# A change to a kernel

A Trainium2 kernel in raw Bass. Each change is traced through the code before it is run; then its result is given, and at the end why.

## The inputs

From the reference program:

~~~python
kernel_name = 'mk_xattn_ffn_d2_seqx_r4_8f97bb'
~~~

The reference program's inputs, by name, type and shape:

~~~text
x: float32 [32, 128, 256]
ctx_1024: float32 [32, 128, 256]
itok_BxS2_0_31: int32 [32, 128]
mask_BxS2_ff1: float32 [32, 128]
L0_xattn_Wq: float32 [256, 256]
L0_xattn_bq: float32 [256]
L0_xattn_Wk: float32 [256, 256]
L0_xattn_bk: float32 [256]
L0_xattn_Wv: float32 [256, 256]
L0_xattn_bv: float32 [256]
L0_xattn_Wo: float32 [256, 256]
L0_xattn_bo: float32 [256]
L0_ffn_router_w: float32 [8, 256]
L0_ffn_w1: float32 [8, 1024, 256]
L0_ffn_w2: float32 [8, 256, 1024]
L0_ffn_expert_scale: float32 [8]
L1_xattn_Wq_c: float32 [256, 256]
L1_xattn_bq_c: float32 [256]
L1_xattn_Wk_s: float32 [256, 256]
L1_xattn_bk_s: float32 [256]
L1_xattn_Wv_s: float32 [256, 256]
L1_xattn_bv_s: float32 [256]
L1_xattn_Wq_s: float32 [256, 256]
L1_xattn_bq_s: float32 [256]
L1_xattn_Wk_c: float32 [256, 256]
L1_xattn_bk_c: float32 [256]
L1_xattn_Wv_c: float32 [256, 256]
L1_xattn_bv_c: float32 [256]
L1_xattn_Wg: float32 [256, 512]
L1_xattn_bg: float32 [256]
L1_ffn_Wg: float32 [256, 8]
L1_ffn_bg: float32 [8]
L1_ffn_W1: float32 [8, 256, 1024]
L1_ffn_W2: float32 [8, 256, 1024]
L1_ffn_W3: float32 [8, 1024, 256]
~~~

## The kernel

This version passes the check below. Parts that the changes do not touch are left out, as marked.

~~~python
from contextlib import ExitStack
import concourse.bass as bass
import concourse.mybir as mybir
ALU = mybir.AluOpType
ACT = mybir.ActivationFunctionType
AX = mybir.AxisListType
F32, F16, I32, U32 = mybir.dt.float32, mybir.dt.float16, mybir.dt.int32, mybir.dt.uint32
P = 128
NB = 32
D = 256
DC = D // P
HEADS, HD = 16, 16
GH = 4
NG = HEADS // GH
E = 8
F = 1024
FC = F // P
# ... lines 18 to 25 left out
CAP = int(T / E * 1.25)
SPARE1 = E * CAP
# ... lines 28 to 33 stand in the diff
def cols(ap, n):
    return ap.unsqueeze(2).to_broadcast([ap.shape[0], ap.shape[1], n])
def build(nc, a, out):
    with ExitStack() as ctx:
# ... lines 38 to 40 left out
        def region(at, size):
            end = [map_begin + at, map_begin + at + size]
            def place(name, shape, dt=F32):
                n = 2 if dt == F16 else 4
# ... lines 45 to 53 left out
        def sem(name):
            s = nc.alloc_semaphore(name=name)
            owned.append(s)
            return s
        psem = sem
# ... lines 59 to 66 left out
        ident16 = sb("ident16", [P, P], F16)
        tri16 = sb("tri16", [P, P], F16)
        ones16 = sb("ones16", [P, P], F16)
# ... lines 70 to 75 left out
        ctxT = sb("ctxT", [P, 2, DC, P])
# ... lines 77 to 79 left out
        psum = ctx.enter_context(nc.psum_tensor("psum", [P, 8, 512], F32))
# ... lines 81 to 91 left out
        ghot = sb("ghot", [P, 2, 8, E])
        tokens = sb("tokens", [P, NB], I32)
# ... lines 94 to 99 stand in the diff
            return (t[b:b + 1, :] if isinstance(b, int) else t[bass.ds(b, 1), :]).to_broadcast([P, t.shape[1]])
        def chunk(t, b):
            t = t[b:b + 1] if isinstance(b, int) else t[bass.ds(b, 1)]
            return t.rearrange("a p f -> (a p) f")
        def ctx_tile(b):
            t = a["ctxT"][b:b + 1] if isinstance(b, int) else a["ctxT"][bass.ds(b, 1)]
            return t.rearrange("a p c t -> (a p) c t")
# ... lines 107 to 109 left out
        def due(v):
            return not isinstance(v, int) or v > 0
# ... lines 112 to 117 left out
        def load_sems(name):
            return [sem(f"{name}_p{i}") for i in range(2)]
        def loads(b, p, m=1):
            return 16 * m + (b - p) * 8 * m
        arena = region(SHARED, WEIGHTS)("arena", [P, E * CH0 * 2 * F], F16)
# ... lines 123 to 126 left out
        a_left, a_cleared = sem("a_left"), sem("a_cleared")
        scat = [sem(f"a_scat{i}") for i in range(4)]
        x3_st, row_st = load_sems("x3_st"), sem("row_st")
# ... lines 130 to 135 left out
        bm, consts = beside("c_bm", [P, 2, DC]), beside("c_consts", [P, 6])
        f_ld, turn_done, turn_out, col_done, col_out, fold_done, fold_out = sem("f_load"), *(psem(f"f_{n}") for n in (
# ... lines 138 to 144 stand in the diff
            if k == 0:
                pe.wait_ge(f_ld, 16 * (len(WN) + len(BN)))
# ... lines 147 to 151 left out
        def turn_act(act, k):
            act.wait_ge(turn_done, k + 1)
            act.activation(flat(score_w[WN[k]]), psum[:, 3 + k, :], ACT.Copy).then_inc(turn_out, 1)
        def fold_pe(pe):
            w = score_w
            def column(at, wt, bias):
                for k in range(DC):
                    for o in range(DC):
                        pe.matmul(psum[:, 2, at + k:at + k + 1], wt[:, o, k * P:(k + 1) * P], bias[:, o:o + 1], start=(o == 0), stop=(o == DC - 1))
# ... lines 161 to 164 left out
            def product(wq, wk, bank):
                for k in range(DC):
                    for o in range(DC):
                        i = pe.matmul(psum[:, bank, k * D:(k + 1) * D], wq[:, o, k * P:(k + 1) * P], wk[:, o, :], start=(o == 0), stop=(o == DC - 1))
# ... lines 169 to 179 left out
        def fold_act(act):
            act.wait_ge(col_done, 1)
            act.activation(bm[:, :, :].rearrange("p d c -> p (d c)"), psum[:, 2, 0:4], ACT.Copy, scale=SC)
            act.activation(consts[:, :], psum[:, 2, 4:10], ACT.Copy, scale=SC).then_inc(col_out, 1)
            for k, t in enumerate((mc, ms)):
                act.wait_ge(fold_done, k + 1)
                act.activation(flat(t), psum[:, 3 + k, :], ACT.Copy).then_inc(fold_out, 1)
        def first_attention():
            work = region(SHARED + WEIGHTS, A_WORK)
            stage = work("stage", [P, 2, F])
            def sa(name, shape, dt=F32):
# ... lines 191 to 197 stand in the diff
            msel = sa("msel", [P, HB, P], F16)
            RB = 2
# ... lines 200 to 206 left out
            dsum, made_code = brief("dsum", [NB, P]), brief("made_code", [NB, 2, NC, P], F16)
            code = sa("code", [P, 2, 2, RB * P], F16)
            codes_d = nc.dram_tensor("dram_codes", (2, NC, NB, P), F16, kind="Internal").ap()
# ... lines 210 to 215 left out
            kT = sa("kT", [P, 2, DC, P])
            v32 = sa("v32", [P, 3, HEADS, 2 * HD])
# ... lines 218 to 220 left out
            mexp = sa("mexp", [P, P], F16)
            mT = sa("mT", [P, P], F16)
            cneg = sa("cneg", [P, 2, HEADS])
            n17 = sa("n17", [P, HEADS, HD + 1])
            rden = sa("rden", [P, HEADS])
# ... lines 226 to 231 left out
            ghots16 = sa("ghots16", [P, RG, E], F16)
# ... lines 233 to 236 left out
            kv_const, q_const, a_const = sem("kv_const"), sem("q_const"), sem("a_const")
            made, ident_ready, fill_ready, sel_steps, sel_ready, qb_ready = (psem(n) for n in (
                "made", "ident_ready", "fill_ready", "sel_steps", "sel_ready", "qb_ready"))
# ... lines 240 to 246 stand in the diff
                "n1_steps", "n1_stat", "n1_rstd", "xn_ready", "xt_done", "xnT_ready"))
            n2_steps, n2_stat, n2_rstd, xn2_ready, x2t_done, x2T_ready = (psem(n) for n in (
                "n2_steps", "n2_stat", "n2_rstd", "xn2_ready", "x2t_done", "x2T_ready"))
            q_done, kv_done, q_ready, k_ready, v_ready = (psem(n) for n in ("q_done", "kv_done", "q_ready", "k_ready", "v_ready"))
            mask_ready, neg_steps, neg_ready = (psem(n) for n in ("mask_ready", "neg_steps", "neg_ready"))
            s_done = [psem(f"s_done{i}") for i in range(NR)]
            st_done = [psem(f"st_done{i}") for i in range(NR)]
            exp_done = [psem(f"exp_done{i}") for i in range(NR)]
            max_steps, m_ready, mt_done, mT_ready, c_ready = (psem(n) for n in ("max_steps", "m_ready", "mt_done", "mT_ready", "c_ready"))
            pv_done = [psem(f"pv_done{i}") for i in range(4)]
            pvT_ready, back_done = psem("pvT_ready"), psem("back_done")
            u_done, comb_steps, att_ready, ot_done, oT_ready = (psem(n) for n in (
                "u_done", "comb_steps", "att_ready", "ot_done", "oT_ready"))
            out_done, res_ready, x1_ready = psem("out_done"), psem("res_ready"), psem("x1_ready")
            lg_done, top_steps, top_done, hot_steps, hot_ready = (psem(n) for n in ("lg_done", "top_steps", "top_done", "hot_steps", "hot_ready"))
            cnt_done, cnt_read, slot_steps, slot_ready, slots_kept = (psem(n) for n in (
                "cnt_done", "cnt_read", "slot_steps", "slot_ready", "slots_kept"))
            d8_ready, e8_ready, prob_ready, sec_ready, w_steps, w_ready = (psem(n) for n in (
# ... lines 265 to 270 left out
            for g, (first, n) in enumerate(GROUPS):
                for j in range(n):
                    group_of[first + j] = (g, j, n)
            def inside(b):
                return 0 <= b < NB
# ... lines 276 to 292 left out
            def nth(b):
                return 16 * (b // 2 + 1)
            def a_sync(sp):
                def load_x(b):
                    if inside(b):
                        if due(b - 3):
                            sp.wait_ge(xn_ready, b - 3)
                        if due(b - 7):
                            sp.wait_ge(x1_ready, b - 7)
# ... lines 302 to 310 stand in the diff
                            sp.wait_ge(mask_ready, RB * (g - 1))
                            sp.wait_ge(st_done[NR - 1], RB * (g - 1))
                        sp.dma_start(tokr[:, g % 2, :], tokf_d[RB * g:RB * (g + 1), :].rearrange("b p -> (b p)").partition_broadcast(P)
                                     ).then_inc(mask_ld[g % 2], 16)
                        for r in range(NR):
                            sp.dma_start(code[32 * r:32 * r + NC, g % 2, :, :], codes_d[:, :, RB * g:RB * (g + 1), :].rearrange("l i b t -> i l (b t)")
                                         ).then_inc(code_ld[g % 2], 16)
                def load_stage(b):
# ... lines 319 to 324 stand in the diff
                        sp.wait_ge(x1_ready, b + 1)
                        sp.dma_start(tile(x1, b), xnew[:, b % 2, :]).then_inc(x1_st[b % 2], 16)
# ... lines 327 to 333 left out
                load_ctx(0)
# ... lines 335 to 340 left out
                load_ctx(1)
# ... lines 342 to 345 left out
                    sp.dma_start(d[at:at + 1, :], zrow[0:1, :]).then_inc(s_const, 16)
                for t, n in ((ids[0], 2 * (SPARE0 + P)), (ids[1], 2 * SPARE1)):
# ... lines 348 to 355 stand in the diff
                    if 8 <= b < 8 + len(BN):
                        sp.dma_start(score_b[:, b - 8, :], a[f"L1_{BN[b - 8]}"]).then_inc(f_ld, 16)
                    if 8 <= b < 8 + len(WN) - 1:
                        load_score(WN[b - 8])
                    if b == NB:
# ... lines 361 to 367 stand in the diff
                        load_stage(b + 1)
                    store(b - 2)
                    store_n(b - 3)
                sp.wait_ge(s_const, 64)
                for p in range(2):
                    sp.wait_ge(x1_st[p], nth(NB - 2 + p))
                    sp.wait_ge(xs_st[p], nth(NB - 2 + p))
                sp.sem_inc(a_left, 1)
            def a_pool(pool):
# ... lines 377 to 398 left out
                pool.memset(v32[:, :, :, HD + 1:2 * HD], 0.0)
                pool.memset(v32[:, :, :, HD:HD + 1], 1.0)
# ... lines 401 to 427 left out
                def mask(b):
                    if inside(b):
                        p = (b // RB) % 2
                        seg = slice(b % RB * P, (b % RB + 1) * P)
                        pool.wait_ge(mask_ld[p], 16 * (b // (2 * RB) + 1))
                        pool.wait_ge(col_ready, 1)
                        if due(b - 2):
# ... lines 435 to 440 stand in the diff
                        pool.tensor_tensor(x8[:, b % 8, :], x8[:, b % 8, :], bob[:, :], ALU.add).then_inc(res_ready, 1)
                def scatter(b, k):
# ... lines 443 to 457 left out
                for b in range(NB):
# ... lines 459 to 474 stand in the diff
                        mask(b + 1)
                    add_bias(b - 1)
                    if inside(b) and b in turn:
                        pool.wait_ge(st_done[NR - 1], b + 1)
# ... lines 479 to 489 stand in the diff
                act.dma_start(wo[:, :, :], a["L0_Wo"]).then_inc(a_const, 16)
# ... lines 491 to 494 left out
                def normalise_x(b):
                    if inside(b):
                        act.wait_ge(n1_rstd, 3 * b + 3)
                        act.wait_ge(x_ld[b % 4], 16 * (b // 4 + 1))
                        if due(b):
                            act.wait_ge(xt_done, b)
                        act.activation(xn[:, :], x8[:, b % 8, :], ACT.Identity, bias=rstd1[:, b % 2, 1:2],
                                       scale=rstd1[:, b % 2, 0:1]).then_inc(xn_ready, 1)
                def xnT_out(b):
                    if inside(b):
# ... lines 505 to 507 left out
                        act.activation(xnT[:, :, :].rearrange("p c t -> p (c t)"), psum[:, 0, 0:D], ACT.Copy).then_inc(xnT_ready, 1)
                def q_out(b):
                    if inside(b):
# ... lines 511 to 515 left out
                        for c in range(DC):
                            for e in range(2):
                                i = act.activation(qeo[:, b % 2, c, e, :], psum[:, 0, c * P:(c + 1) * P], ACT.Identity,
                                                   bias=qbias[:, c, e:e + 1], scale=qscale[:, e:e + 1])
                        i.then_inc(q_ready, 1)
                def k_out(b):
                    if inside(b):
                        act.wait_ge(kv_done, b + 1)
                        if b == 0:
                            act.wait_ge(kv_const, 48)
# ... lines 526 to 538 stand in the diff
                        act.activation(mT[:, :], psum[:, SB, 0:P // 2].bitcast(F16), ACT.Copy).then_inc(mT_ready, 1)
                def cexp(b):
                    if inside(b):
# ... lines 542 to 545 left out
                        act.activation(cneg[:, b % 2, :].rearrange("p (c r e) -> p r c e", c=DC, r=NR), m, ACT.Exp, scale=-1.0,
                                       bias=negrow[:, b % 3, 0:1]).then_inc(c_ready, 1)
                def expo(b, r):
                    if inside(b):
# ... lines 550 to 555 left out
                        act.activation(pT[:, r, :, :].rearrange("p j q -> p (j q)"), psum[:, SB + r, :], ACT.Exp,
                                       bias=amc[:, b:b + 1]).then_inc(exp_done[r], 1)
                def pvT_out(b):
                    if inside(b):
# ... lines 560 to 563 left out
                        act.activation(oT[:, :, :].rearrange("p t q -> p (t q)"), psum[:, 7, :], ACT.Copy).then_inc(pvT_ready, 1)
                def oT_out(b):
                    if inside(b):
# ... lines 567 to 569 left out
                        act.activation(attT[:, :, :].rearrange("p c t -> p (c t)"), psum[:, 7, 0:D], ACT.Copy).then_inc(oT_ready, 1)
                def high(b):
                    if inside(b):
                        act.wait_ge(stage_ld[b % 2], nth(b))
                        act.activation(piece(arena, b, 0), stage[:, b % 2, :], ACT.Copy, scale=W_SCALE).then_inc(stage_hi, 1)
                def normalise_x1(b):
                    if inside(b):
# ... lines 577 to 579 left out
                        if due(b - 1):
                            act.wait_ge(xs_st[p], nth(b - 2))
                            act.wait_ge(x2t_done, b - 1)
                        act.activation(xn2[:, p, :], xnew[:, p, :], ACT.Identity, bias=rstd2[:, p, 1:2],
                                       scale=rstd2[:, p, 0:1]).then_inc(xn2_ready, 1)
                def x2T_out(b):
                    if inside(b):
# ... lines 587 to 589 left out
                        act.activation(xn2T[:, :, :].rearrange("p c t -> p (c t)"), psum[:, 1, 0:D], ACT.Copy).then_inc(x2T_ready, 1)
# ... lines 591 to 596 left out
                def second_exp(g):
                    n = WGROUPS[g][1]
                    act.wait_ge(prob_ready, g + 1)
# ... lines 600 to 605 stand in the diff
                    q_out(b + 1)
                    pvT_out(b - 1)
# ... lines 608 to 612 left out
                    expo(b, 0)
                    expo(b, 1)
# ... lines 615 to 621 stand in the diff
                        turn_act(act, b - NB + 1)
                    if weights_of(b - 3) is not None:
# ... lines 624 to 626 left out
            def a_pe(pe):
# ... lines 628 to 637 left out
                def scores(b):
                    if inside(b):
# ... lines 640 to 647 left out
                        for c in range(DC):
                            for e in range(2):
                                for r in range(NR):
                                    g = slice(32 * r, 32 * r + 32)
                                    j = 2 * c + e
                                    i = pe.matmul(psum[:, SB + r, j * P:(j + 1) * P], qeo[g, p, c, e, :], kT[g, p, c, :],
# ... lines 654 to 656 left out
                def transpose_m(b):
                    if inside(b):
                        pe.wait_ge(m_ready, b + 1)
                        pe.transpose(psum[:, SB, 0:P // 2].bitcast(F16), mexp[:, :], ident16[:, :]).then_inc(mt_done, 1)
                def scores_t(b):
                    if inside(b):
# ... lines 663 to 673 left out
                        for c in range(DC):
                            for r in range(NR):
                                g = slice(32 * r, 32 * r + 32)
                                i = pe.matmul(psum[:, SB + r, 2 * c * P:(2 * c + 2) * P], kT[g, p, c, :],
# ... lines 678 to 680 left out
                def values(b):
                    if inside(b):
                        for r in range(NR):
                            pe.wait_ge(exp_done[r], b + 1)
                        pe.wait_ge(v_ready, b + 1)
                        for h in range(HEADS):
                            c, r, e, t, j = h // 8, (h % 8) // 2, h % 2, h // 4, h % 4
                            i = pe.matmul(psum[32 * j:32 * j + 32, 7, t * P:(t + 1) * P], v32[:, b % 3, h, :], pT[:, r, 2 * c + e, :],
# ... lines 689 to 697 left out
                def unseen(b):
                    if inside(b):
# ... lines 700 to 705 left out
                        pe.matmul(psum[:, 2, 0:HEADS * (HD + 1)].rearrange("p (h d) -> p h d", h=HEADS), other[:, b % 3, :], v32[:, b % 3, :, 0:HD + 1],
# ... lines 707 to 715 left out
                def project_q(b):
                    if inside(b):
# ... lines 718 to 720 left out
                        for o in range(DC):
                            for c in range(DC):
                                i = pe.matmul(psum[:, 0, o * P:(o + 1) * P], wq[:, c, o * P:(o + 1) * P], xnT[:, c, :],
                                              start=(c == 0), stop=(c == DC - 1))
# ... lines 725 to 733 stand in the diff
                        if due(b - 4):
                            pe.wait_ge(x2T_ready, b - 4)
# ... lines 736 to 747 stand in the diff
                        pe.wait_ge(att_ready, b + 1)
                        for c in range(DC):
                            i = pe.transpose(psum[:, 7, c * P:(c + 1) * P], att[:, c * P:(c + 1) * P], ident[:, :])
                        i.then_inc(ot_done, 1)
                def project_o(b):
                    if inside(b):
                        pe.wait_ge(oT_ready, b + 1)
                        for c in range(DC):
                            i = pe.matmul(psum[:, 2, 0:D], attT[:, c, :], wo[:, c, :], start=(c == 0), stop=(c == DC - 1))
                        i.then_inc(out_done, 1)
                def transpose_x1(b):
                    if inside(b):
                        pe.wait_ge(xn2_ready, b + 1)
                        if b + 5 <= NB:
                            pe.wait_ge(k_ready, b + 5)
                            pe.wait_ge(v_ready, b + 5)
# ... lines 764 to 796 left out
                def values_bias():
                    pe.wait_ge(a_const, 96)
                    pe.wait_ge(col_ready, 1)
                    for c in range(DC):
                        i = pe.matmul(psum[:, 2, 0:D], bvc[:, c:c + 1].to_broadcast([P, P]), wo[:, c, :], start=(c == 0), stop=(c == DC - 1))
# ... lines 802 to 825 left out
            def a_dve(dve, tables):
# ... lines 827 to 834 left out
                def stats1(b):
                    if inside(b):
                        dve.wait_ge(x_ld[b % 4], 16 * (b // 4 + 1))
# ... lines 838 to 844 left out
                def residual(b):
                    if inside(b):
# ... lines 847 to 849 left out
                        if due(b - 1):
                            dve.wait_ge(x1_st[p], nth(b - 2))
# ... lines 852 to 884 left out
                def combine(b):
                    if inside(b):
# ... lines 887 to 892 left out
                        dve.tensor_tensor(n17[:, :, :], psum[:, 2, 0:n].rearrange("p (h d) -> p h d", h=HEADS),
                                          cols(cneg[:, b % 2, :], HD + 1), ALU.mult).then_inc(comb_steps, 1)
                        dve.wait_ge(comb_steps, 3 * b + 1)
                        dve.tensor_tensor(n17[:, :, :], n17[:, :, :], psum[:, 7, :].rearrange("p (h d) -> p h d", h=HEADS)[:, :, 0:HD + 1], ALU.add).then_inc(comb_steps, 1)
                        dve.wait_ge(comb_steps, 3 * b + 2)
                        dve.reciprocal(rden[:, :], n17[:, :, HD:HD + 1].rearrange("p h a -> p (h a)")).then_inc(comb_steps, 1)
                        dve.wait_ge(comb_steps, 3 * b + 3)
                        dve.tensor_tensor(att[:, :].rearrange("p (h d) -> p h d", h=HEADS), n17[:, :, 0:HD],
                                          cols(rden[:, :], HD), ALU.mult).then_inc(att_ready, 1)
                def low(b):
                    if inside(b):
                        dve.wait_ge(stage_hi, b + 1)
                        dve.scalar_tensor_tensor(out=piece(arena, b, 1), in0=stage[:, b % 2, :], scalar=W_SCALE,
                                                 in1=piece(arena, b, 0), op0=ALU.mult, op1=ALU.subtract).then_inc(stage_lo, 1)
# ... lines 907 to 920 left out
                def hots(g):
# ... lines 922 to 929 left out
                    dve.tensor_tensor(gd8[:, at:to, :], gtop[:, at:to, :], gtop[:, at:to, 0:1].to_broadcast([P, n, 8]), ALU.subtract).then_inc(d8_ready, 1)
# ... lines 931 to 961 left out
                def probability(g):
# ... lines 963 to 972 left out
                    dve.scalar_tensor_tensor(out=gz[:, 2, 0:n], in0=ge8[:, 0:n, 1:2].rearrange("p j a -> p (j a)"), scalar=1.0, in1=gz[:, 1, 0:n],
                                             op0=ALU.subtract, op1=ALU.mult).then_inc(prob_ready, 1)
# ... lines 975 to 990 left out
                                      gw[:, 0:n, :].rearrange("p j k -> p (j k)"), ALU.mult).then_inc(w_ready, 1)
# ... lines 992 to 997 stand in the diff
                dve.tensor_scalar(amc[:, :], psum[:, 2, NB:2 * NB], -NEG, NEG, ALU.mult, ALU.add).then_inc(col_ready, 1)
# ... lines 999 to 1054 left out
        def first_experts():
            work = region(SHARED + WEIGHTS, STAGED + 41 * 1024)
            stage = work("b_tables", [P, 2, F])
            def sa(name, shape, dt=F32):
                return work("b_" + name, shape, dt)
            flat = stage[:, :, :].rearrange("p a f -> p (a f)")
            more = flat[:, 0:E * NB].rearrange("p (e k) -> p e k", e=E)
            big, hotj = (flat[:, i * N_B * E:(i + 1) * N_B * E].rearrange("p (j e) -> p j e", e=E) for i in range(2))
            ygt = flat[:, 0:2 * NB * E].rearrange("p (k e) -> p k e", e=E)
            nblk, bend, bend2, base, lim = (flat[:, 2 * N_B * E + i * E:2 * N_B * E + (i + 1) * E] for i in range(5))
# ... lines 1065 to 1075 left out
            t_steps, t_ready = psem("t_steps"), psem("t_ready")
            tsteps = Steps(0, 0)
            FIRST = 8
            g_ld, i_ld = [sem(f"b_gather{i}") for i in range(NX)], [sem(f"b_ids{i}") for i in range(NX)]
            xT_ld = [sem(f"b_xT{i}") for i in range(NT)]
            hT_ld, y_st = load_sems("b_hT"), load_sems("b_store")
            hT_high, xT_high = sem("b_hT_high"), sem("b_xT_high")
            xhi_ready, xlo_ready, up_done, silu_done, hi_done, lo_done, down_done, y_ready = (psem(f"b_{n}") for n in (
                "xhi", "xlo", "up", "silu", "hi", "lo", "down", "y"))
            def nth(j, n=2):
                return 16 * (j // n + 1)
            def inside(j):
                return 0 <= j < N_B
            def b_pool(pool, clear, scaled):
                def load_ids(j):
                    if inside(j):
                        if j == FIRST:
                            pool.wait_ge(t_ready, 2)
                        if due(j - NX + 1):
                            pool.wait_ge(g_ld[j % NX], nth(j - NX, NX))
                        pool.indirect_dma_start(gi[:, j % NX, :], None, ids[0], bass.IndirectOffsetOnAxis(ap=ypos[:, j:j + 1], axis=0)
                                                ).then_inc(i_ld[j % NX], 16)
                def gather(j):
                    if inside(j):
# ... lines 1100 to 1102 left out
                        pool.wait_ge(i_ld[j % NX], nth(j, NX))
# ... lines 1104 to 1116 left out
                for p in range(2):
                    pool.wait_ge(y_st[p], nth(N_B - 2 + (N_B + p) % 2))
            def tables(dve):
# ... lines 1120 to 1131 left out
                dve.tensor_tensor(nblk[:, :], bend[:, :], nblk[:, :], ALU.subtract).then_inc(t_steps, 1)
# ... lines 1133 to 1138 left out
            def of_blocks(dve, lo, hi):
# ... lines 1140 to 1153 left out
                dve.scalar_tensor_tensor(out=aj[:, r], in0=aj[:, r], scalar=float(SPARE0), in1=used[:, r], op0=ALU.subtract, op1=ALU.mult).then_inc(t_steps, 1)
# ... lines 1155 to 1157 left out
            def of_slots(dve):
# ... lines 1159 to 1161 left out
                dve.tensor_tensor(lim[:, 1:E], base[:, 1:E], base[:, 0:E - 1], ALU.subtract).then_inc(t_steps, 1)
# ... lines 1163 to 1171 left out
                dve.tensor_tensor(sl, sl, ysl[:, :], ALU.subtract).then_inc(t_steps, 1)
                dve.wait_ge(t_steps, k.next())
            def b_dve(dve):
                def low_x(j):
                    if inside(j):
                        p = j % NT
                        dve.wait_ge(xhi_ready, j + 1)
                        dve.scalar_tensor_tensor(out=x16[:, p, 1, :], in0=xg[:, j % NX, :], scalar=X_SCALE, in1=x16[:, p, 0, :],
                                                 op0=ALU.mult, op1=ALU.subtract).then_inc(xlo_ready, 1)
                def low_h(j):
                    if inside(j):
                        p = j % 2
                        dve.wait_ge(hi_done, j + 1)
                        dve.scalar_tensor_tensor(out=h16[:, p, 1, :], in0=hid[:, p, :], scalar=H_SCALE, in1=h16[:, p, 0, :],
                                                 op0=ALU.mult, op1=ALU.subtract).then_inc(lo_done, 1)
# ... lines 1187 to 1192 left out
            def b_act(act, load_weights):
                def high_x(j):
                    if inside(j):
                        p = j % NT
                        act.wait_ge(g_ld[j % NX], nth(j, NX))
                        if due(j - NT + 1):
                            act.wait_ge(xT_ld[p], nth(j - NT, NT))
                        if j == NT:
                            act.wait_ge(xT_high, 16)
                        act.activation(x16[:, p, 0, :], xg[:, j % NX, :], ACT.Copy, scale=X_SCALE).then_inc(xhi_ready, 1)
                def silu(j):
                    if inside(j):
# ... lines 1205 to 1207 left out
                        for half in range(2):
                            act.wait_ge(up_done, 2 * j + half + 1)
                            act.activation(hid[:, p, half * 512:(half + 1) * 512], psum[:, 1 + 2 * p + half, :], ACT.Silu,
                                           scale=1.0 / (X_SCALE * W_SCALE)).then_inc(silu_done, 1)
                        act.wait_ge(silu_done, 2 * j + 2)
                        if due(j - 1):
                            act.wait_ge(hT_ld[p], nth(j - 2))
                        if j == 2:
                            act.wait_ge(hT_high, 16)
                        act.activation(h16[:, p, 0, :], hid[:, p, :], ACT.Copy, scale=H_SCALE).then_inc(hi_done, 1)
                def y_out(j):
                    if inside(j):
                        p = j % 2
                        act.wait_ge(down_done, j + 1)
                        if due(j - 1):
                            act.wait_ge(y_st[p], nth(j - 2))
                        act.activation(ys[:, p, :], psum[:, 6 + p, 0:D], ACT.Copy, scale=1.0 / (H_SCALE * W_SCALE)).then_inc(y_ready, 1)
# ... lines 1225 to 1231 left out
            def b_pe(pe):
# ... lines 1233 to 1236 left out
                def up(j):
                    if inside(j):
# ... lines 1239 to 1244 left out
                        else:
                            pe.wait_ge(xT_ld[j % NT], nth(j, NT))
                        if due(j - 1):
                            pe.wait_ge(silu_done, 2 * (j - 1))
                        for half in range(2):
                            terms = [(a_, b_, c) for c in range(DC) for a_, b_ in ((0, 0), (0, 1), (1, 0))]
# ... lines 1251 to 1258 left out
                def down(j):
                    if inside(j):
# ... lines 1261 to 1264 left out
                        else:
                            pe.wait_ge(hT_ld[p], nth(j))
                        if due(j - 1):
                            pe.wait_ge(y_ready, j - 1)
                        terms = [(c, a_, b_) for c in range(FC) for a_, b_ in ((0, 0), (0, 1), (1, 0))]
# ... lines 1270 to 1280 left out
            def b_sync(sp, first_rows):
# ... lines 1282 to 1319 left out
                for p in range(2):
                    sp.wait_ge(y_st[p], nth(N_B - 2 + (N_B + p) % 2))
            return b_sync, b_pool, b_act, b_pe, b_dve, tables
        def second_attention():
            early, in_tables = region(SHARED + WEIGHTS + STAGED + 41 * 1024, A_WORK - STAGED - 41 * 1024), region(SHARED + WEIGHTS, STAGED)
            work = region(SHARED, 44 * 1024)
            def sa(name, shape, dt=F32):
                return work("c_" + name, shape, dt)
# ... lines 1328 to 1337 left out
            w_split, x_high, x_low = psem("c_wsplit"), psem("c_xhigh"), psem("c_xlow")
            gi = se("gi", [P, NB, 2], U32)
            NY = 4
# ... lines 1341 to 1362 left out
            c_const, c_cast = sem("c_const"), psem("c_cast")
            yg_ld, x_ld, ctx_ld = [sem(f"c_gather{i}") for i in range(NY)], [sem(f"c_row{i}") for i in range(6)], load_sems("c_ctx")
            xs_st, scat = load_sems("c_xs_st"), [sem(f"c_scat{i}") for i in range(NS)]
            x2_steps, x2_ready, n1_stat, n1_rstd, xn_ready, xt_done, xnT_ready = (psem(f"c_{n}") for n in (
                "x2s", "x2", "n1stat", "n1rstd", "xn", "xt", "xnT"))
            ts_done, tc_done, ts_out, tc_out, vs_done, vc_done, vs_ready, vc_ready = (psem(f"c_{n}") for n in (
                "tsp", "tcp", "tso", "tco", "vsp", "vcp", "vs", "vc"))
            s_done, m_steps, m_ready, e_done, p_steps, p_ready, tp_done, pT_ready = (psem(f"c_{n}") for n in (
                "s", "ms", "m", "e", "ps", "p", "tp", "pT"))
            pv_done, both_ready, gate_done, th_ready, r_steps, r_ready, back_done, x3_ready = (psem(f"c_{n}") for n in (
# ... lines 1373 to 1382 left out
            def inside(b):
                return 0 <= b < NB
# ... lines 1385 to 1391 left out
            def nth(b, n=2):
                return 16 * (b // n + 1)
# ... lines 1394 to 1417 left out
            def load_ctx(sp, b):
                if inside(b):
                    if due(b - 1):
                        sp.wait_ge(s_done, b - 1)
                    sp.dma_start(ctxT[:, b % 2, :, :], ctx_tile(b)).then_inc(ctx_ld[b % 2], 16)
# ... lines 1423 to 1517 left out
            def c_act(act):
# ... lines 1519 to 1522 left out
                def normalise_x(b):
                    if inside(b):
                        act.wait_ge(n1_rstd, 3 * b + 3)
                        if due(b):
                            act.wait_ge(xt_done, b)
                        act.activation(xn[:, :], x6[:, b % 6, :], ACT.Identity, bias=rstd1[:, b % 2, 1:2], scale=rstd1[:, b % 2, 0:1]).then_inc(xn_ready, 1)
# ... lines 1529 to 1536 left out
                def turned_out(b, d, t, done, ready, scale):
                    if inside(b):
# ... lines 1539 to 1541 left out
                        for c in range(DC):
                            i = act.activation(t[:, b % 2, c, :], psum[:, 0, d * D + c * P:d * D + (c + 1) * P], ACT.Identity,
                                               bias=bm[:, d, c:c + 1], scale=scale)
# ... lines 1545 to 1578 left out
                def normalise_x3(b):
                    if inside(b):
# ... lines 1581 to 1585 left out
                        act.activation(xn2[:, p, :], xnew[:, p, :], ACT.Identity, bias=rstd2[:, p, 1:2],
                                       scale=rstd2[:, p, 0:1]).then_inc(xn2_ready, 1)
# ... lines 1588 to 1963 left out
        def second_experts():
            work = region(SHARED + 44 * 1024, WEIGHTS - 44 * 1024)
            def sa(name, shape, dt=F32):
                return work("d_" + name, shape, dt)
# ... lines 1968 to 2053 left out
            def d_pe(pe):
# ... lines 2055 to 2061 left out
                def up(e, p, fc, q):
# ... lines 2063 to 2070 left out
                    for m in range(2):
                        terms = [(c, px, pw) for c in range(DC) for px, pw in ((0, 0), (1, 0), (0, 1))]
# ... lines 2073 to 2332 left out
~~~

## The check

Each version is built for the chip and then run in the instruction-level simulator with its race detector on. The run must end, and the outputs must be finite and agree with the reference within bounds. A version can fail by a data race, a semaphore race, a deadlock, NaN or inf, wrong values, a read of memory that it has not written, or a refusal by the build. The simulator fills memory that was never written with NaN and refuses most reads of bytes that still belong to an earlier tile.

## Change 1, to the kernel above

~~~diff
--- before.py
+++ after.py
@@ -28,6 +28,7 @@
 CBLK = CAP // P
 X_SCALE, W_SCALE, H_SCALE = 64.0, 1024.0, 64.0
 M_SCALE = 16.0
+CTX_SCALE = 16.0
 CH0 = 4
 def rows(ap, n):
     return ap.unsqueeze(1).to_broadcast([ap.shape[0], n, ap.shape[1]])
@@ -94,6 +95,7 @@
         k128, jrow, prow, pcol = sb("k128", [P, NB]), sb("jrow", [P, BLOCKS0]), sb("prow", [P, BLOCKS0]), sb("pcol", [P, 1])
         etab, ypos = sb("etab", [P, BLOCKS0], I32), sb("ypos", [P, BLOCKS0], U32)
         s_const = sem("const_loaded")
+        flat = lambda t: t[:, :, :].rearrange("p c d -> p (c d)")
         def tile(t, b):
             return t[b * P:(b + 1) * P, :] if isinstance(b, int) else t[bass.ds(b * P, P), :]
         def row(t, b):
@@ -138,7 +140,6 @@
             "turn", "turno", "col", "colo", "fold", "foldo"))
         kept = len(owned)
         SC = D ** -0.5
-        flat = lambda t: t[:, :, :].rearrange("p c d -> p (c d)")
         bqc, bks, bqs, bkc = (score_b[:, i, :] for i in range(len(BN)))
         mc, ms = score_w["Wq_c"], score_w["Wq_s"]
         def turn_pe(pe, k):
@@ -191,7 +192,10 @@
                 return work(name, shape, dt)
             NR, SB = 4, 3
             HB = HEADS // NR
-            wq, wk, wv, wo = (sa(n, [P, DC, D]) for n in ("wq", "wk", "wv", "wo"))
+            wq, wo = (sa(n, [P, DC, D]) for n in ("wq", "wo"))
+            wk16, wv16 = (sa(n, [P, 2, DC, D], F16) for n in ("wk16", "wv16"))
+            wk, wv = (stage[:, 1, i * DC * D:(i + 1) * DC * D].rearrange("p (c d) -> p c d", c=DC) for i in range(2))
+            ctx16 = flat(ctxT[:, 1, :, :]).bitcast(F16).rearrange("p (h c t) -> p h c t", h=2, c=DC)
             bq, bk = sa("bq", [P, DC]), sa("bk", [P, DC])
             bob, bvc = sa("bob", [P, D]), sa("bvc", [P, DC])
             qscale, qbias = sa("qscale", [P, 2]), sa("qbias", [P, DC, 2])
@@ -240,7 +244,8 @@
             bo_done, bo_ready, code_steps, code_ready, code_st, code_ld = (
                 psem("bo_done"), psem("bo_ready"), psem("code_steps"), psem("code_ready"), sem("code_st"), load_sems("code_ld"))
             row_ld, rowf_ready, rowt_done, col_ready = sem("row_ld"), psem("rowf_ready"), psem("rowt_done"), psem("col_ready")
-            x_ld, ctx_ld, mask_ld = [sem(f"x_ld{i}") for i in range(4)], load_sems("ctx_ld"), load_sems("mask_ld")
+            x_ld, ctx_ld, mask_ld = [sem(f"x_ld{i}") for i in range(4)], sem("ctx_ld"), load_sems("mask_ld")
+            kv_high, kv_low, ctx_split = psem("kv_high"), psem("kv_low"), psem("ctx_split")
             x1_st, xs_st, stage_ld = load_sems("x1_st"), load_sems("xs_st"), load_sems("stage_ld")
             stage_hi, stage_lo = psem("stage_hi"), psem("stage_lo")
             n1_steps, n1_stat, n1_rstd, xn_ready, xt_done, xnT_ready = (psem(n) for n in (
@@ -302,9 +307,9 @@
                         sp.dma_start(x8[:, b % 8, :], tile(a["x"], b)).then_inc(x_ld[b % 4], 16)
                 def load_ctx(b):
                     if inside(b):
-                        if due(b - 1):
-                            sp.wait_ge(kv_done, b - 1)
-                        sp.dma_start(ctxT[:, b % 2, :, :], ctx_tile(b)).then_inc(ctx_ld[b % 2], 16)
+                        if due(b):
+                            sp.wait_ge(ctx_split, 3 * b)
+                        sp.dma_start(ctxT[:, 0, :, :], ctx_tile(b)).then_inc(ctx_ld, 16)
                 def load_rows(g):
                     if 0 <= g < NB // RB:
                         if due(g - 1):
@@ -319,6 +324,8 @@
                     if inside(b):
                         if due(b - 1):
                             sp.wait_ge(stage_lo, b - 1)
+                        if b == 1:
+                            sp.wait_ge(kv_low, 2)
                         sp.dma_start(stage[:, b % 2, :], chunk(a["L0_w"], b)).then_inc(stage_ld[b % 2], 16)
                 def store(b):
                     if inside(b):
@@ -348,8 +355,8 @@
                     sp.dma_start(t.rearrange("(p n) a -> p (n a)", p=P), no_token[:, 0:n // P]).then_inc(s_const, 16)
                 load_stage(0)
                 load_rows(1)
-                load_ctx(2)
                 load_stage(1)
+                load_ctx(3)
                 def load_score(n):
                     sp.dma_start(score_w[n][:, :, :], a[f"L1_{n}"]).then_inc(f_ld, 16)
                 for b in range(NB + 3):
@@ -361,7 +368,7 @@
                         sp.wait_ge(q_done, NB)
                         load_score("Wk_c")
                     load_x(b + 4)
-                    load_ctx(b + 3)
+                    load_ctx(b + 4)
                     if b > 0 and b % RB == 0:
                         load_rows(b // RB + 1)
                     if b > 0:
@@ -435,6 +442,16 @@
                             pool.wait_ge(u_done, b - 2)
                             pool.wait_ge(neg_ready, b - 2)
                         pool.tensor_scalar(other[:, b % 3, :], tokr[:, p, seg], tokc[:, b:b + 1], 0.5, ALU.is_equal, ALU.is_lt).then_inc(mask_ready, 1)
+                def split_ctx(b):
+                    if inside(b):
+                        pool.wait_ge(ctx_ld, 16 * (b + 1))
+                        if due(b):
+                            pool.wait_ge(kv_done, b)
+                        pool.tensor_scalar(ctxT[:, 0, :, :], ctxT[:, 0, :, :], CTX_SCALE, None, ALU.mult).then_inc(ctx_split, 1)
+                        pool.wait_ge(ctx_split, 3 * b + 1)
+                        pool.tensor_copy(ctx16[:, 0, :, :], ctxT[:, 0, :, :]).then_inc(ctx_split, 1)
+                        pool.wait_ge(ctx_split, 3 * b + 2)
+                        pool.tensor_tensor(ctx16[:, 1, :, :], ctxT[:, 0, :, :], ctx16[:, 0, :, :], ALU.subtract).then_inc(ctx_split, 1)
                 def add_bias(b):
                     if inside(b):
                         pool.wait_ge(xn_ready, b + 1)
@@ -459,16 +476,19 @@
                     for k in range(2):
                         turn.setdefault(scattered_at(b, k), []).append((b, k))
                 norm1(0)
+                split_ctx(0)
                 norm1(1)
                 pool.wait_ge(q_const, 32)
                 pool.wait_ge(sel_ready, 1)
                 pool.tensor_tensor(qbias[:, :, :], cols(bq[:, :], 2), rows(qscale[:, :], DC), ALU.mult).then_inc(qb_ready, 1)
                 norm1(2)
+                split_ctx(1)
                 norm1(3)
                 mask(0)
                 mask(1)
                 pool.wait_ge(bo_ready, 1)
                 pool.wait_ge(s_const, 64)
+                split_ctx(2)
                 for b in range(NB + 5):
                     norm2(b - 2)
                     if b > 0:
@@ -479,11 +499,12 @@
                     for c in turn.get(b, ()):
                         scatter(*c)
                     norm1(b + 4)
+                    split_ctx(b + 3)
                 for p in range(4):
                     pool.wait_ge(scat[p], scattered(len(GROUPS) - 1, p))
             def a_act(act):
                 for t, s in ((wk, a["L0_Wk"]), (wv, a["L0_Wv"])):
-                    act.dma_start(t[:, :, :], s).then_inc(kv_const, 16)
+                    act.dma_start(t, s).then_inc(kv_const, 16)
                 act.dma_start(bk[:, :], a["L0_bk"]).then_inc(kv_const, 16)
                 act.dma_start(wq[:, :, :], a["L0_Wq"]).then_inc(q_const, 16)
                 act.dma_start(bq[:, :], a["L0_bq"]).then_inc(q_const, 16)
@@ -526,13 +547,15 @@
                         if due(b - 1):
                             act.wait_ge(st_done[NR - 1], b - 1)
                         for c in range(DC):
-                            i = act.activation(kT[:, b % 2, c, :], psum[:, 1, c * P:(c + 1) * P], ACT.Identity, bias=bk[:, c:c + 1])
+                            i = act.activation(kT[:, b % 2, c, :], psum[:, 1, c * P:(c + 1) * P], ACT.Identity, bias=bk[:, c:c + 1],
+                                               scale=1.0 / (CTX_SCALE * W_SCALE))
                         i.then_inc(k_ready, 1)
                 def v_out(b):
                     if inside(b):
                         if due(b - 2):
                             act.wait_ge(u_done, b - 2)
-                        act.activation(v32[:, b % 3, :, 0:HD], psum[:, 1, 256:512].rearrange("p (h d) -> p h d", h=HEADS), ACT.Copy).then_inc(v_ready, 1)
+                        act.activation(v32[:, b % 3, :, 0:HD], psum[:, 1, 256:512].rearrange("p (h d) -> p h d", h=HEADS), ACT.Copy,
+                                       scale=1.0 / (CTX_SCALE * W_SCALE)).then_inc(v_ready, 1)
                 def mT_out(b):
                     if inside(b):
                         act.wait_ge(mt_done, b + 1)
@@ -600,6 +623,10 @@
                     if due(g):
                         act.wait_ge(w_ready, g)
                     act.activation(gsec[:, 0:n], gz[:, 2, 0:n], ACT.Exp).then_inc(sec_ready, 1)
+                normalise_x(0)
+                act.wait_ge(kv_const, 48)
+                for t, t16 in ((wk, wk16), (wv, wv16)):
+                    act.activation(t16[:, 0, :, :], t, ACT.Copy, scale=W_SCALE).then_inc(kv_high, 1)
                 for b in range(-3, NB + 7):
                     k_out(b + 1)
                     v_out(b + 1)
@@ -615,7 +642,8 @@
                     expo(b, 2)
                     expo(b, 3)
                     oT_out(b - 1)
-                    normalise_x(b + 3)
+                    if b > -3:
+                        normalise_x(b + 3)
                     normalise_x1(b - 2)
                     if b in (NB, NB + 2):
                         turn_act(act, b - NB)
@@ -725,9 +753,9 @@
                         i.then_inc(q_done, 1)
                 def project_kv(b):
                     if inside(b):
-                        pe.wait_ge(ctx_ld[b % 2], nth(b))
+                        pe.wait_ge(ctx_split, 3 * b + 3)
                         if b == 0:
-                            pe.wait_ge(kv_const, 48)
+                            pe.wait_ge(kv_low, 2)
                         if due(b):
                             pe.wait_ge(k_ready, b)
                             pe.wait_ge(v_ready, b)
@@ -736,12 +764,13 @@
                             pe.wait_ge(top_done, b - 4)
                         if last_of(b - 6) is not None:
                             pe.wait_ge(cnt_read, last_of(b - 6) + 1)
+                        terms = [(c, px, pw) for c in range(DC) for px, pw in ((0, 0), (0, 1), (1, 0))]
                         for o in range(DC):
-                            for c in range(DC):
-                                pe.matmul(psum[:, 1, o * P:(o + 1) * P], wk[:, c, o * P:(o + 1) * P], ctxT[:, b % 2, c, :],
-                                          start=(c == 0), stop=(c == DC - 1))
-                        for c in range(DC):
-                            i = pe.matmul(psum[:, 1, 256:512], ctxT[:, b % 2, c, :], wv[:, c, :], start=(c == 0), stop=(c == DC - 1))
+                            for n, (c, px, pw) in enumerate(terms):
+                                pe.matmul(psum[:, 1, o * P:(o + 1) * P], wk16[:, pw, c, o * P:(o + 1) * P], ctx16[:, px, c, :],
+                                          start=(n == 0), stop=(n == len(terms) - 1))
+                        for n, (c, px, pw) in enumerate(terms):
+                            i = pe.matmul(psum[:, 1, 256:512], ctx16[:, px, c, :], wv16[:, pw, c, :], start=(n == 0), stop=(n == len(terms) - 1))
                         i.then_inc(kv_done, 1)
                 def transpose_o(b):
                     if inside(b):
@@ -992,6 +1021,10 @@
                 stats1(0)
                 dve.wait_ge(row_ld, 32)
                 dve.tensor_copy(rows_f[:, 0, :], rows_i[:, :]).then_inc(rowf_ready, 1)
+                for i, (t, t16) in enumerate(((wk, wk16), (wv, wv16))):
+                    dve.wait_ge(kv_high, i + 1)
+                    dve.scalar_tensor_tensor(out=t16[:, 1, :, :], in0=t, scalar=W_SCALE, in1=t16[:, 0, :, :],
+                                             op0=ALU.mult, op1=ALU.subtract).then_inc(kv_low, 1)
                 stats1(1)
                 dve.wait_ge(rowt_done, 1)
                 dve.tensor_copy(tokc[:, :], psum[:, 2, 0:NB])
~~~

### Trace

1. The hunks in the diff's order.
   - `CTX_SCALE = 16.0` is added, and `flat` moves up.
   - `wk` and `wv` become views of `stage[:, 1, ...]`. `wk16` and `wv16` are new F16 tiles. `ctx16` is an F16 view of `ctxT[:, 1]`.
   - `ctx_ld` becomes one semaphore. `kv_high`, `kv_low` and `ctx_split` are new.
   - `load_ctx` always fills `ctxT[:, 0]` and waits on `ctx_split` at 3b. `load_stage(1)` waits on `kv_low`.
   - In the sync prologue `load_ctx(2)` is removed and `load_ctx(3)` is added after `load_stage(1)`. The loop's `load_ctx(b + 3)` becomes `load_ctx(b + 4)`.
   - Pool gains `split_ctx`, called for 0, 1 and 2, then for `b + 3` in the loop.
   - ACT's weight DMAs take `t`. `k_out` and `v_out` gain a scale. `normalise_x(0)` and two weight casts precede the ACT loop, and the loop skips `normalise_x` at b = -3.
   - `project_kv` uses three F16 terms per chunk. DVE makes the low halves of the weights.

2. Shapes and space. `wk` and `wv` took DC * D * 4 = 2048 bytes each, 4096 together. `wk16` and `wv16` take 2 * 2 * 256 * 2 = 2048 bytes each, again 4096, so the sum is unchanged. `stage[:, 1, :]` holds 1024 fp32 and the two views use 512 each. `ctxT[:, 1]` is 2 * 128 = 256 fp32, which is 512 F16 = h 2 × c 2 × t 128. All of these fit exactly.

3. Operand rules. `split_ctx` runs on Pool and touches SBUF only. The casts on ACT and the subtraction on DVE also work in SBUF. The matmuls write fp32 into bank 1, at columns 0:256 and 256:512, each group with its own start and stop, one after another. The Trainium skill, PSUM page, warns only about groups that are open at once in one bank and quadrant. Here each group ends before the next starts, in disjoint columns, so no partial sum is lost.

4. Are the weights written before they are read, and is `stage[:, 1]` overwritten too early? The two DMAs and the `bk` load bring `kv_const` to 48. ACT waits `act.wait_ge(kv_const, 48)`, writes the high halves and raises `kv_high` to 1 and then 2. DVE waits `kv_high` at i + 1, reads `t` and the high half, and raises `kv_low` to 2. The stage load at b = 1 has `sp.wait_ge(kv_low, 2)`, and PE at b = 0 waits on the same value. The views are dead by then, so these accesses are ordered.

5. Scales. The product carries 16 * 1024, and `k_out` and `v_out` multiply by `1.0 / (CTX_SCALE * W_SCALE)`. The bias is added after the scale, as the skill's ScalarE page gives `func(scale * in + bias)`. The terms (0,0), (0,1), (1,0) leave out only low times low. The values are consistent.

6. Does `normalise_x` still run for each tile once? `normalise_x(0)` comes before the loop, b = -2 gives tile 1, and so on. The skipped trip is the one that would repeat tile 0.

7. Is the split ordered within one tile? The first step raises `ctx_split` to 3b+1, the second waits for that and raises it to 3b+2, and the third waits and raises it to 3b+3. The wait `kv_done` ≥ b keeps `ctx16` until PE has finished the previous tile. PE waits 3b+3 before it reads. The in-place multiply of `ctxT[:, 0]` follows `ctx_ld` ≥ 16(b+1), and the next load follows 3b+3. The design is sound per tile, provided each tile is loaded.

8. Which tiles are loaded? The calls on the sync queue, in issue order: the prologue has `load_ctx(0)` and `load_ctx(1)`, both on unchanged lines. The former `load_ctx(2)` between `load_rows(1)` and `load_stage(1)` is deleted. After `load_stage(1)` comes `load_ctx(3)`. The loop calls `load_ctx(b + 4)`: 4 at b = 0, 5 at b = 1, up to 31 at b = 27, after which `inside` stops it. The sequence is 0, 1, 3, 4, ..., 31.

9. Could tile 2 be loaded on a line left out? The earlier prologue had 0, 1 and 2 visible and its loop went on from 3, so the passing version loaded each tile once. The hunk headers around here give offsets -348/+355 and -361/+368, both +7, so no other line was added between them. A second unseen load of tile 2 would have given the old version an extra 16 on `ctx_ld[0]`, against its wait of `nth(b)`. Nothing printed supports such a line.

10. The values by hand. `load_ctx(0)` has no wait, since `due(0)` is false, and brings `ctx_ld` to 16. `split_ctx(0)` brings `ctx_split` to 3. `load_ctx(1)` waits for 3 and brings `ctx_ld` to 32. PE's tile 0 raises `kv_done` to 1, `split_ctx(1)` waits for 32 and 1 and brings `ctx_split` to 6. Next on sync is `load_ctx(3)`, with `sp.wait_ge(ctx_split, 9)`.

11. Who raises `ctx_split` from 6 to 9? Only `split_ctx(2)` on Pool, which begins with `pool.wait_ge(ctx_ld, 48)`. The only DMA that could bring `ctx_ld` from 32 to 48 is the one behind the sync wait for 9. Sync therefore waits for Pool and Pool waits for sync. Neither wait can ever be met, and the sync queue also holds back the later `load_x`, `load_stage` and stores.

12. Does an earlier fault come first? The accesses before this point, the weight views, tile 0 and tile 1, are closed by the waits in steps 4 and 7. No NaN reaches an output, because the run halts in the prologue. The loop call `split_ctx(b + 3)` is never reached.

13. Weighing. The arithmetic, the space and the per-tile ordering hold up. The missing load of tile 2 makes a cycle between `ctx_split` ≥ 9 and `ctx_ld` ≥ 48 on every schedule, with no choice of timing that avoids it. The forecast is a hang near the start of the first attention phase, with the sync and Pool queues stuck on each other.

Verdict before the run: it deadlocks (chance of passing: 3 in 100).

### Result

The version deadlocked.

~~~text
DeadlockException: Deadlock detected!
simulate(): machine quiescent with 5 timeline(s) still parked — deadlock:
  Core 0: SP waits for PL, PL waits for SP.
  Core 0: SP is stuck at I-246 (DMACopy, kernel.py:312): ctx_split (Sem146) is 6 and must be >= 9. PL I-1723 (TensorScalarPtr, kernel.py:450) would add 1, but comes 1 instruction after I-1722, where PL is stuck; 89 more instructions would add to it.
  Core 0: PL is stuck at I-1722 (EventSemaphore, just before kernel.py:450): ctx_ld (Sem141) is 32 and must be >= 48. SP I-246 (DMACopy, kernel.py:312) would add 16, but SP is stuck at it; 28 more instructions would add to it.
  Core 0: ACT is stuck at I-4545 (EventSemaphore, just before kernel.py:550): kv_done (Sem168) is 2 and must be >= 3. PE I-10083 (Matmult, kernel.py:773) would add 1, but comes 18 instructions after I-10065, where PE is stuck; 29 more instructions would add to it.
  Core 0: DVE is stuck at I-34587 (EventSemaphore, just before kernel.py:871): x_ld0 (Sem137) is 16 and must be >= 32. SP I-248 (DMACopy, kernel.py:307) would add 16, but comes 1 instruction after I-246, where SP is stuck; 6 more instructions would add to it.
  Core 0: PE is stuck at I-10065 (EventSemaphore, just before kernel.py:770): ctx_split (Sem146) is 6 and must be >= 9. PL I-1723 (TensorScalarPtr, kernel.py:450) would add 1, but comes 1 instruction after I-1722, where PL is stuck; 89 more instructions would add to it.
~~~

## Trying a fix

Step 11 of the trace found this fault. SP's `ctx_split` at 6 against 9 is the wait in `load_ctx(3)`; PL's `ctx_ld` at 32 against 48 is the wait in `split_ctx(2)`. The prologue must supply the dropped `load_ctx(2)` ahead of `load_ctx(3)`.

~~~diff
--- before.py
+++ after.py
@@ -357,4 +357,5 @@
                 load_rows(1)
                 load_stage(1)
+                load_ctx(2)
                 load_ctx(3)
                 def load_score(n):
~~~

`load_ctx(2)` needs only `ctx_split` ≥ 6, which the run reached, and brings `ctx_ld` to 48. `split_ctx(2)` then finds `kv_done` at 2 and raises `ctx_split` to 9 for `load_ctx(3)`. The loop continues from tile 4, so every tile is loaded once. The remaining risk is the deeper run-ahead: `load_ctx(b + 4)` holds back that trip's stage load and stores until Pool's `split_ctx(b + 3)`. The printed waits show no second cycle. Chance of passing: 86 in 100.

The patched version passed the check.

The run confirms that loading tile 2 ends the cycle and that the rest of the change, which the hung run had reached only in part, passes the check; the patched version was not run on a chip. The patch cures the fault and takes back only the deletion of `load_ctx(2)`, which now stands one line lower. In the loop `load_ctx(b + 4)` still holds that trip's stage load and stores until `split_ctx(b + 3)` is done. The change shifts the distance of no other load.

## Why change 1 failed

The code's own two waits decide the case: the next adder of each is queued behind the other, so no schedule can meet them. Before the change, the prologue's `load_ctx(2)` and the loop from 3 gave each tile its load, and each load from tile 2 on waited only for `kv_done` of the tile two before. A chip would hang on the same waits (not run); the Trainium skill's page on debugging hangs lists an unsatisfiable set of semaphore waits as a usual cause.

The trace in hindsight. The verdict was right. Step 8 decided it by listing the loads and finding tile 2 absent; steps 10 and 11 turned that into the cycle that the message prints. Step 9 ruled out a hidden load of tile 2 from the equal header offsets and the old semaphore counts, and the message's count of remaining adders agrees with it. Step 12 says too broadly that the run halts in the prologue: that holds for sync and Pool, while the message shows ACT in its loop, waiting in `k_out(2)` for `kv_done` at 3.

To carry over. When a change shifts a prefetch distance or reuses one buffer for a stream, list every tile index that prologue and loop load together, and check that each load's wait can be met by work on tiles already loaded.
